# A change to a kernel

A Trainium2 kernel in raw Bass. Each change is traced through the code before it is run; then its result is given, and at the end why.

## The inputs

The reference program's inputs, by name, type and shape:

~~~text
L0_attn_hidden_states: float32 [8, 256, 256]
L0_attn_Wq: float32 [2048, 256]
L0_attn_Wk: float32 [2048, 256]
L0_attn_Wv: float32 [2048, 256]
L0_attn_Wg: float32 [2048, 256]
L0_attn_Wo: float32 [256, 2048]
L0_attn_Ws1: float32 [16, 256]
L0_attn_Ws2: float32 [1024, 16]
L0_attn_bs2: float32 [1024]
L0_attn_g_norm_weight: float32 [128]
L0_ffn_gate_W_packed: int32 [2048, 128]
L0_ffn_gate_scales: float32 [2048, 8]
L0_ffn_up_W_packed: int32 [2048, 128]
L0_ffn_up_scales: float32 [2048, 8]
L0_ffn_down_W_packed: int32 [256, 1024]
L0_ffn_down_scales: float32 [256, 64]
~~~

## The kernel

This version passes the check below. Parts that the changes do not touch are left out, as marked.

~~~python
from contextlib import ExitStack
import numpy as np
import concourse.bass as bass
from concourse import mybir
F32 = mybir.dt.float32
F32R = mybir.dt.float32r
F16 = mybir.dt.float16
I32 = mybir.dt.int32
ALU = mybir.AluOpType
ACT = mybir.ActivationFunctionType
AX_X = mybir.AxisListType.X
P = 128
B, T, D = 8, 256, 256
H, DK, DV, M = 16, 128, 128, 64
RANK = 16
MLP = 2048
HP = H // 2
BP = B // 2
TOK = 2 * T
KT = D // P
NT = TOK // P
NF = MLP // HP
EPS = 1e-5
CLAMP = 32.0
SCALE = DK ** -0.5
GELU_A, GELU_C = 0.044715, 0.7978845608028654
STEPS = HP * BP
GROUP = 32
SLOT_K = 3 * GROUP
W_VG, W_QK, W_GU, W_OD = range(4)
SC_SLOTS = {"A": (0, 1, 2, 3), "S": (4,), "K": (5,), "W": (6, 7, 8, 9), "E": (10,)}
SC_STEP = 11
def build(nc, x, w_qkvg, w_packed, w_scaled, w_slot, w_slot1, g_norm, rope_tab, out):
    with ExitStack() as ctx:
        def sb(name, shape, dt=F32):
            return ctx.enter_context(nc.sbuf_tensor(name, shape, dt))
        def sem(name):
            return ctx.enter_context(nc.semaphore(name))
# ... lines 39 to 48 left out
        scaled = sb("scaled", [P, 1280])
        ws2_raw = sb("ws2_raw", [SLOT_K, P])
        ws2 = sb("ws2", [SLOT_K, P], F32R)
        h1 = sb("h1", [SLOT_K, BP, TOK], F32R)
        gn = sb("gn", [P, 1])
        rope = sb("rope", [P, 2, T])
        mask_a = sb("mask_a", [P, 2, P])
        mask_w = sb("mask_w", [P, 2, P])
        ident = sb("ident", [P, P])
        esT = [sb(f"esT{i}", [P, TOK]) for i in range(2)]
        enzT = [sb(f"enzT{i}", [P, TOK]) for i in range(2)]
        esJ = sb("esJ", [P, NT, P])
        okz = sb("okz", [P, TOK])
        qkT = sb("qkT", [P, 4, TOK])
# ... lines 63 to 65 left out
        G = [sb(f"G{i}", [P, NT * 256]) for i in range(2)]
        th = [sb(f"th{i}", [P, 256]) for i in range(2)]
        At = [sb(f"At{i}", [P, 3, P]) for i in range(4)]
        Wt = [sb(f"Wt{i}", [P, 3, P]) for i in range(4)]
# ... lines 70 to 89 left out
        bank = [ctx.enter_context(nc.psum_tensor(f"bank{i}", [P, 512], F32)) for i in range(8)]
# ... lines 91 to 96 left out
        A_full, S_full, W_full, E_full = sem("A_full"), sem("S_full"), sem("W_full"), sem("E_full")
        ok_full, K_full, pT_full, o_full, ogT_full, out_full = (
            sem("ok_full"), sem("K_full"), sem("pT_full"), sem("o_full"), sem("ogT_full"), sem("out_full"))
        vg_full, qk_full, ffn_full = sem("vg_full"), sem("qk_full"), sem("ffn_full")
        xT_full, h1_full = sem("xT_full"), sem("h1_full")
        ws2_hi = sem("ws2_hi")
        scales_set, out_w, gn_half = sem("scales_set"), sem("out_w"), sem("gn_half")
        A_off, W_off, v_ready, gtanh, p_ready, osq_done = (
            sem("A_off"), sem("W_off"), sem("v_ready"), sem("gtanh"), sem("p_ready"), sem("osq_done"))
        ogT_hi, ff_sq, ff_tanh, inter_hi = sem("ogT_hi"), sem("ff_sq"), sem("ff_tanh"), sem("inter_hi")
        swapped, es_ready, J_ready, w_hi = sem("swapped"), sem("es_ready"), sem("J_ready"), sem("w_hi")
        xh_done, h1_done, ws1_hi = sem("xh_done"), sem("h1_done"), sem("ws1_hi")
        A_diag, W_diag, G_ready, okz_done, mx_done = (
            sem("A_diag"), sem("W_diag"), sem("G_ready"), sem("okz_done"), sem("mx_done"))
        rs_done, rs2_done, ms_done, msn_done, mse_done, scal_done = (
            sem("rs_done"), sem("rs2_done"), sem("ms_done"), sem("msn_done"),
            sem("mse_done"), sem("scal_done"))
        og_done, ogT_lo, acc_done, qe_ready = sem("og_done"), sem("ogT_lo"), sem("acc_done"), sem("qe_ready")
        ff_arg, ff_gelu, inter_done = sem("ff_arg"), sem("ff_gelu"), sem("inter_done")
        cos_done, sin_done, clip_done, scan_done, enz_ready = (
# ... lines 117 to 124 left out
        const_set, consts, ws1_lo, xpow_done = sem("const_set"), sem("consts"), sem("ws1_lo"), sem("xpow_done")
# ... lines 126 to 135 left out
        def wait(eng, s, value):
            if not isinstance(value, int) or value > 0:
                eng.wait_ge(s, value)
        def tokens(bp, tile=None):
            return slice(bp * TOK, (bp + 1) * TOK) if tile is None else slice(
                bp * TOK + tile * P, bp * TOK + (tile + 1) * P)
        def sc_bank(bp, kind, i=0):
            return sc[(SC_STEP * bp + SC_SLOTS[kind][i]) % 2]
        def each_stage(eng, stage):
            for bp in range(BP):
                stage(0, bp, bp == 0, False)
            with eng.Fori(1, HP - 1) as hp:
                for bp in range(BP):
                    stage(hp, bp, False, False)
            for bp in range(BP):
                stage(HP - 1, bp, False, bp == BP - 1)
        def three(pe, dst, stat, mov, start, stop):
            pe.matmul(dst, stat[0], mov[0], start=start, stop=False)
            pe.matmul(dst, stat[0], mov[1], start=False, stop=False)
            return pe.matmul(dst, stat[1], mov[0], start=False, stop=stop)
# ... lines 156 to 183 left out
        def _(pe):
            def project_vg(n, bp, hp, i, free):
                if i == 0:
                    wait(pe, w_lo, 4 * hp + W_VG + 1)
                if free:
                    pe.wait_ge(ff_gelu if i % 2 == 0 else inter_done, 2 * (n - 1) + i // 2 + 1)
                for k in range(KT):
                    mm = three(pe, pj[i][:, :], [a[:, k, tokens(bp, i)] for a in xhl],
                               [w[:, k, :] for w in wvg], k == 0, k == KT - 1)
                mm.then_inc(vg_full, 1)
            def project_qk(n, bp, hp, i):
                if i == 0:
                    wait(pe, w_lo, 4 * hp + W_QK + 1)
                pe.wait_ge(G_ready, 4 * n + i + 1)
                for k in range(KT):
                    mm = three(pe, pj[i][:, :], [w[:, k, i * P:(i + 1) * P] for w in wqk],
                               [a[:, k, tokens(bp)] for a in xhl], k == 0, k == KT - 1)
                mm.then_inc(qk_full, 1)
            def mlp_up(st, bp, hp, i):
                if i == 0:
                    wait(pe, w_lo, 4 * hp + W_GU + 1)
                pe.wait_ge(cos_done, 4 * st + i + 1)
                col = (i % 2 * 2 + i // 2) * P
                for k in range(KT):
                    mm = three(pe, pj[i][:, :], [w[:, k, col:col + P] for w in wgu],
                               [a[:, k, tokens(bp)] for a in xhl], k == 0, k == KT - 1)
                mm.then_inc(ffn_full, 1)
            def slot_scores(n, bp, hp):
                if bp == 0:
                    pe.wait_ge(ws2_lo, 4 * hp + 4)
                pe.matmul(sc_bank((bp - 1) % BP, "S")[:, :] if n is not None else sc[1][:, :],
                          ws2[:, :], h1[:, bp, :], start=True, stop=True).then_inc(S_full, 1)
            def slot_transpose(dst, src):
                for i in range(NT):
                    mm = pe.transpose(dst[:, i * P:(i + 1) * P], src[:, i * P:(i + 1) * P], ident[:, :])
                mm.then_inc(E_full, 1)
            def scores(st, bp, i, hp):
                h, b = i // 2, i % 2
                if b == 0:
                    pe.wait_ge(roped, 4 * st + 2 * h + 2)
                dst = sc_bank(bp, "A", i)
                t0 = b * T
                pe.matmul(dst[:, 0:T], qkT[:, 2 * h + 1, t0:t0 + P], qkT[:, 2 * h, t0:t0 + T],
                          start=True, stop=True)
                pe.matmul(dst[:, T:T + P], qkT[:, 2 * h + 1, t0 + P:t0 + T], qkT[:, 2 * h, t0 + P:t0 + T],
                          start=True, stop=True).then_inc(A_full, 1)
            def slot_reads(st):
                pe.wait_ge(A_off, 4 * st + 4)
                pe.wait_ge(J_ready, st + 1)
                for b in range(2):
                    c = b * T
                    halves = [(rg[0][h * M:(h + 1) * M, :], At[2 * h + b], slice(h * M, (h + 1) * M)) for h in range(2)]
                    for dst, a, m in halves:
                        pe.matmul(dst[:, c:c + T], esJ[:, 2 * b, m], a[:, 0:2, :].rearrange("p n t -> p (n t)"),
                                  start=True, stop=False)
                    for dst, a, m in halves:
                        mm = pe.matmul(dst[:, c + P:c + T], esJ[:, 2 * b + 1, m], a[:, 2, :], start=False, stop=True)
                mm.then_inc(ok_full, 1)
            def slot_rows(st, bp):
                pe.wait_ge(okz_done, st + 1)
                dst = sc_bank(bp, "K")
                for i in range(NT):
                    mm = pe.transpose(dst[:, i * P:(i + 1) * P], okz[:, i * P:(i + 1) * P], ident[:, :])
                mm.then_inc(K_full, 1)
            def slot_weights(st, bp, b):
                t0 = b * T
                pair = [(sc_bank(bp, "W", 2 * b + h), slice(h * M, (h + 1) * M)) for h in range(2)]
                for dst, g in pair:
                    pe.matmul(dst[:, 0:T], esT[bp % 2][g, t0:t0 + P], qe[g, t0:t0 + T], start=True, stop=True)
                for dst, g in pair:
                    mm = pe.matmul(dst[:, T:T + P], esT[bp % 2][g, t0 + P:t0 + T], qe[g, t0 + P:t0 + T],
                                   start=True, stop=True)
                mm.then_inc(W_full, 2)
            def values(st, bp, b):
                pe.wait_ge(W_off, 4 * st + 2 * b + 2)
                for h in range(2):
                    w = Wt[2 * b + h]
                    v0 = vS[bp % 2][:, 2 * b, h * DV:(h + 1) * DV]
                    v1 = vS[bp % 2][:, 2 * b + 1, h * DV:(h + 1) * DV]
                    c = h * DV
                    pe.matmul(rg[b][:, c:c + DV], w[:, 0, :], v0, start=True, stop=True)
                    c += 256
                    pe.matmul(rg[b][:, c:c + DV], w[:, 1, :], v0, start=True, stop=False)
                    mm = pe.matmul(rg[b][:, c:c + DV], w[:, 2, :], v1, start=False, stop=True)
                mm.then_inc(o_full, 1)
            def gated_transpose(done):
                pe.wait_ge(og_done, 2 * done)
                for h in range(2):
                    for i in range(NT):
                        mm = pe.transpose(rg[h][:, i * P:(i + 1) * P],
                                          og[:, i * 256 + h * DV:i * 256 + (h + 1) * DV], ident[:, :])
                    mm.then_inc(ogT_full, 1)
            def outputs(done, b, hp, free_okz):
# ... lines 277 to 281 left out
                elif free_okz is not None:
                    pe.wait_ge(okz_done, free_okz)
                for tt in range(2):
                    cols = slice((2 * b + tt) * P, (2 * b + tt + 1) * P)
# ... lines 286 to 291 left out
            def transpose_x(bp):
                pe.wait_ge(xn_done, bp + 1)
                for k in range(KT):
                    if bp == 1:
                        pe.wait_ge(xh_done, k + 1)
                        pe.wait_ge(xl_done, k + 1)
                    if bp == 2 and k == 0:
                        pe.wait_ge(h1_done, 4)
                        pe.wait_ge(h1_lo, 2)
                    if bp == 2 and k == 1:
                        pe.wait_ge(h1_done, 4)
                        pe.wait_ge(h1_lo, 2)
                    if bp == 3 and k == 0:
                        pe.wait_ge(okz_done, 1)
                    if bp == 3 and k == 1:
                        pe.wait_ge(qe_ready, 1)
                    for i in range(NT):
                        mm = pe.transpose(rg[k][:, i * P:(i + 1) * P], xn[bp][:, i, k::KT], ident[:, :])
                    mm.then_inc(xT_full, 1)
            def slot_inner(bp, dst):
# ... lines 312 to 316 left out
                mm.then_inc(h1_full, 1)
            pe.wait_ge(consts, 1)
            transpose_x(0)
            pe.wait_ge(ws1_lo, 1)
# ... lines 321 to 335 left out
            def stage(hp, bp, first, last):
# ... lines 337 to 340 left out
                for i in (0, 1):
                    if first and i == 1:
                        pe.wait_ge(clip_done, 1)
                    elif first or i == 1:
                        pe.wait_ge(J_ready, st + 1)
                    else:
                        pe.wait_ge(W_off, 4 * st)
                    scores(st, bp, i, hp)
                mlp_up(st, bp, hp, 0)
                mlp_up(st, bp, hp, 1)
                for i in (2, 3):
                    pe.wait_ge(A_off, 4 * st + i - 1)
                    scores(st, bp, i, hp)
                mlp_up(st, bp, hp, 2)
                mlp_up(st, bp, hp, 3)
                if not first:
                    gated_transpose(st)
                if not last:
                    pe.wait_ge(A_off, 4 * st + 3)
                    slot_scores(st, nbp, nhp)
                if not last:
                    project_vg(st + 1, nbp, nhp, 0, True)
                if first:
                    transpose_x(2)
                if not last:
# ... lines 366 to 379 left out
                if not last:
                    project_vg(st + 1, nbp, nhp, 3, True)
                pe.wait_ge(p_ready, st + 1)
                if first:
                    pe.wait_ge(h1_done, 6)
# ... lines 385 to 388 left out
                    mm = pe.transpose(rg[1][:, i * P:(i + 1) * P], sm[:, i * P:(i + 1) * P], ident[:, :])
                mm.then_inc(pT_full, 1)
                if not last:
                    project_qk(st + 1, nbp, nhp, 0)
                    project_qk(st + 1, nbp, nhp, 1)
                pe.wait_ge(qe_ready, st + 1)
                pe.wait_ge(A_off, 4 * st + 4)
                if not last:
                    pe.wait_ge(clip_done, st + 2)
                slot_weights(st, bp, 0)
                if not last:
                    project_qk(st + 1, nbp, nhp, 2)
                if first:
                    transpose_x(3)
                if not last:
                    project_qk(st + 1, nbp, nhp, 3)
                pe.wait_ge(W_off, 4 * st + 2)
                slot_weights(st, bp, 1)
                pe.wait_ge(v_ready, 4 * st + 4)
                if first:
                    slot_inner(3, rg[1])
                else:
                    pe.wait_ge(acc_done, 2 * st)
                values(st, bp, 0)
                if not last:
                    pe.wait_ge(es_ready, st + 2)
                    pe.wait_ge(W_off, 4 * st + 3)
                    slot_transpose(sc_bank(bp, "E", 0), esT[nbp % 2])
                if first:
                    pe.wait_ge(h1_done, 8)
                    pe.wait_ge(h1_lo, 4)
                values(st, bp, 1)
            each_stage(pe, stage)
# ... lines 422 to 425 left out
        def _(act):
            def split_hi(hp, which):
                if which == W_VG:
                    wait(act, vg_full, 16 * hp)
                    act.wait_ge(raw_in, 16 * hp + 16)
                    dst, src = wvg[0][:, :, :], raw_k[:, :, 512:1024]
                elif which == W_QK:
                    wait(act, qk_full, 16 * hp)
                    act.wait_ge(raw_in, 16 * hp + 16)
                    dst, src = wqk[0][:, :, :], raw_k[:, :, 0:512]
                elif which == W_GU:
                    wait(act, ffn_full, 16 * hp)
                    act.wait_ge(mlp_w, 2 * hp + 2)
                    dst, src = wgu[0][:, :, :], mlp_raw
                else:
                    wait(act, out_full, 8 * hp)
                    act.wait_ge(out_w, hp + 1)
                    act.wait_ge(down_w, 2 * hp + 2)
                    dst, src = wod[0][:, :, :].rearrange("p s c -> p (s c)"), od_raw
                act.activation(dst, src, ACT.Copy).then_inc(w_hi, 1)
            def prepare_scales(hp):
                act.wait_ge(scaled_in, 16 * hp + 16)
                act.activation(scaled[:, 0:512], scaled[:, 0:512], ACT.Copy, scale=2.0 ** 14)
                act.activation(scaled[:, 512:768], scaled[:, 512:768], ACT.Copy, scale=2.0 ** 13).then_inc(scales_set, 1)
            def prepare_out(hp):
                act.wait_ge(w_lo, 4 * hp + W_QK + 1)
                act.activation(od_raw[:, 0:512], scaled[:, 768:1280], ACT.Copy, scale=gn[:, 0:1]).then_inc(out_w, 1)
            def split_slot(hp):
                wait(act, S_full, BP * hp)
                act.wait_ge(ws2_in, 16 * hp + 16)
                act.activation(ws2[:, :], ws2_raw[:, :], ACT.Copy).then_inc(ws2_hi, 1)
            def copy_v(n, par, i):
                act.wait_ge(vg_full, 4 * n + i + 1)
                if i == 0:
                    wait(act, o_full, 2 * (n - 1))
                act.activation(vS[par][:, i, :], pj[i][:, 0:256], ACT.Copy).then_inc(v_ready, 1)
                wait(act, G_ready, 4 * n + i - 1)
                act.activation(th[i % 2][:, :], pj[i][:, 256:512], ACT.Tanh, scale=0.5).then_inc(gtanh, 1)
            def swap_halves(n, i):
                act.wait_ge(qk_full, 4 * n + i + 1)
                wait(act, roped, 4 * n + i - 1)
                act.activation(xs[i % 2][0:64, :], pj[i][64:128, :], ACT.Copy)
                act.activation(xs[i % 2][64:128, :], pj[i][0:64, :], ACT.Copy).then_inc(swapped, 1)
            def slot_exp(n, par):
                act.wait_ge(clip_done, n + 1)
                act.activation(esT[par][:, :], esT[par][:, :], ACT.Exp).then_inc(es_ready, 1)
            def copy_J(n, src):
                act.wait_ge(E_full, n + 1)
                wait(act, ok_full, n)
                act.activation(esJ[:, :, :].rearrange("p n m -> p (n m)"), src, ACT.Copy).then_inc(J_ready, 1)
            def softmax_exp(st, bp):
                act.wait_ge(mx_done, st + 1)
                wait(act, pT_full, st)
                wait(act, rs_done, st)
                src = sc_bank(bp, "K")
                for g in range(8):
                    c = slice(g * M, (g + 1) * M)
                    ins = act.activation(sm[:, c], src[:, c], ACT.Exp, bias=mx[:, g:g + 1], accum_out=ssum[:, g:g + 1])
                ins.then_inc(p_ready, 1)
            def off_diagonal(diag, done, dst, bp, kind, st, i, scale):
                act.wait_ge(diag, 4 * st + i + 1)
                act.activation(dst[i][:, 1, :], sc_bank(bp, kind, i)[:, P:2 * P], ACT.Copy,
                               scale=scale).then_inc(done, 1)
            def square_o(st, b):
                act.wait_ge(o_full, 2 * st + b + 1)
                wait(act, ms_done, 2 * st + b)
                act.activation(osq[:, :], rg[b][:, :], ACT.Square).then_inc(osq_done, 1)
            def gated_hi(done, h):
                act.wait_ge(ogT_full, 2 * (done - 1) + h + 1)
                wait(act, out_full, 2 * (done - 1))
                act.activation(ogT[0][h][:, :], rg[h][:, :], ACT.Copy).then_inc(ogT_hi, 1)
            def gate_square(st, e):
                act.wait_ge(ffn_full, 4 * st + 2 * e + 1)
                wait(act, inter_done, 2 * (st - 1) + e + 1)
                act.activation(ffa[e][:, :], pj[2 * e][:, :], ACT.Square,
                               scale=GELU_A ** 0.5).then_inc(ff_sq, 1)
            def gate_tanh(st, e):
                act.wait_ge(ff_arg, 2 * st + e + 1)
                act.activation(ffb[e][:, :], ffb[e][:, :], ACT.Tanh, scale=GELU_C).then_inc(ff_tanh, 1)
            def hidden_hi(st, e):
                act.wait_ge(inter_done, 2 * st + e + 1)
                wait(act, out_full, 2 * st)
                act.activation(inter[0][e][:, :], ffb[e][:, :], ACT.Copy).then_inc(inter_hi, 1)
            def x_hi(bp):
                for k in range(KT):
                    act.wait_ge(xT_full, KT * bp + k + 1)
                    act.activation(xh[:, k, tokens(bp)], rg[k][:, :], ACT.Copy).then_inc(xh_done, 1)
            def inner_copy(bp, src):
                act.wait_ge(h1_full, bp + 1)
                for g in range(2):
                    rows = slice(g * GROUP, g * GROUP + RANK)
                    act.activation(h1[rows, bp, :], src[rows, :], ACT.Copy).then_inc(h1_done, 1)
            act.wait_ge(ws1_in, 16)
            for k in range(KT):
                ins = act.activation(ws1_s[0][:, k, :], ws1[:, k, :], ACT.Copy)
            ins.then_inc(ws1_hi, 1)
            act.wait_ge(const_set, 4)
            split_hi(0, W_VG)
            x_hi(0)
# ... lines 525 to 533 left out
            act.wait_ge(const_in, 32)
            act.activation(gn[:, :], gn[:, :], ACT.Copy, scale=0.5).then_inc(gn_half, 1)
            act.wait_ge(gn_half, 1)
            prepare_out(0)
# ... lines 538 to 542 left out
            swap_halves(0, 2)
            inner_copy(1, rg[0])
            swap_halves(0, 3)
            def stage(hp, bp, first, last):
                st = 4 * hp + bp
                npar = (bp + 1) % 2
                a_args = (A_diag, A_off, At, bp, "A", st)
                w_args = (W_diag, W_off, Wt, bp, "W", st)
                more = not (isinstance(hp, int) and hp == HP - 1)
                off_diagonal(*a_args, 0, SCALE)
                off_diagonal(*a_args, 1, SCALE)
                gate_square(st, 0)
                gate_tanh(st, 0)
                if bp == 1:
                    split_hi(hp, W_OD)
                if bp == 3 and more:
                    split_hi(hp + 1, W_VG)
                off_diagonal(*a_args, 2, SCALE)
                off_diagonal(*a_args, 3, SCALE)
                gate_square(st, 1)
                if not first:
                    gated_hi(st, 0)
                    gated_hi(st, 1)
                gate_tanh(st, 1)
                if not last:
# ... lines 568 to 582 left out
                    copy_v(st + 1, npar, 3)
                hidden_hi(st, 0)
                hidden_hi(st, 1)
                if not last:
                    swap_halves(st + 1, 0)
                    swap_halves(st + 1, 1)
                off_diagonal(*w_args, 0, 1.0)
                off_diagonal(*w_args, 1, 1.0)
                if bp == 3 and more:
                    split_hi(hp + 1, W_GU)
                if bp == 2 and more:
                    split_slot(hp + 1)
                if first:
                    x_hi(3)
                if not last:
                    swap_halves(st + 1, 2)
                    swap_halves(st + 1, 3)
                off_diagonal(*w_args, 2, 1.0)
                off_diagonal(*w_args, 3, 1.0)
                if first:
                    inner_copy(3, rg[1])
                square_o(st, 0)
                if not last:
                    copy_J(st + 1, sc_bank(bp, "E", 0)[:, :])
                square_o(st, 1)
# ... lines 608 to 610 left out
        @block.vector
        def _(dve):
            cos = rope[:, 0, :].unsqueeze(1).to_broadcast([P, 2, T])
            sin = rope[:, 1, :].unsqueeze(1).to_broadcast([P, 2, T])
            def two(ap):
                return ap.rearrange("p (b t) -> p b t", b=2)
            def diagonal(full, done, dst, bp, kind, st, i, mask, used):
                dve.wait_ge(full, 4 * st + i + 1)
                wait(dve, *used)
                src = sc_bank(bp, kind, i)[:, 0:3 * P].rearrange("p (n t) -> p n t", n=3)
                dve.tensor_tensor(dst[i][:, 0:3:2, :], src[:, 0:3:2, :], mask[:, :, :], ALU.mult).then_inc(done, 1)
            def sum_squares(st, b):
                dve.wait_ge(osq_done, 2 * st + b + 1)
                wait(dve, msn_done, st)
                dve.tensor_reduce(ms[:, 4 * b:4 * b + 4], osq[:, :].rearrange("p (g d) -> p g d", g=4),
                                  AX_X, ALU.add).then_inc(ms_done, 1)
            def norm_arg(done):
                dve.wait_ge(ms_done, 2 * done)
                dve.wait_ge(rs2_done, done)
                wait(dve, mse_done, done - 1)
                dve.tensor_tensor(msn[:, :], ms[:, :], rs2[:, :], ALU.mult).then_inc(msn_done, 1)
                dve.wait_ge(msn_done, done)
                wait(dve, pow_done, done - 1)
                dve.tensor_scalar(mse[:, :], msn[:, :], 1.0 / DV, EPS, ALU.mult, ALU.add).then_inc(mse_done, 1)
            def gate_scale(done):
                dve.wait_ge(pow_done, done)
                wait(dve, og_done, 2 * (done - 1))
                dve.tensor_tensor(scal[:, :], rstd[:, :], rs[:, :], ALU.mult).then_inc(scal_done, 1)
                dve.wait_ge(scal_done, done)
                wait(dve, ogT_full, 2 * (done - 1))
            def gate_o(par, b):
                for q in range(4):
                    c = slice((4 * b + q) * P, (4 * b + q + 1) * P)
                    ins = dve.scalar_tensor_tensor(
                        out=og[:, c], in0=rg[b][:, q * P:(q + 1) * P], scalar=scal[:, 4 * b + q:4 * b + q + 1],
                        in1=G[par][:, c], op0=ALU.mult, op1=ALU.mult)
                ins.then_inc(og_done, 1)
            def gated_lo(done, h):
                dve.wait_ge(ogT_hi, 2 * (done - 1) + h + 1)
                wait(dve, out_full, 2 * (done - 1))
                dve.tensor_tensor(ogT[1][h][:, :], rg[h][:, :], ogT[0][h][:, :].bitcast(F32),
                                  ALU.subtract).then_inc(ogT_lo, 1)
            def clip(n, par, src):
                dve.wait_ge(S_full, n + 1)
                wait(dve, W_full, 4 * (n - 1))
                wait(dve, scan_done, 2 * (n - 1))
                dve.tensor_scalar(esT[par][:, :], src, CLAMP, -CLAMP, ALU.min, ALU.max).then_inc(clip_done, 1)
            def gate_g(n, par, i):
                dve.wait_ge(gtanh, 4 * n + i + 1)
                if i == 0:
                    wait(dve, og_done, 2 * (n - 1))
                dve.scalar_tensor_tensor(out=G[par][:, i * 256:(i + 1) * 256], in0=th[i % 2][:, :], scalar=1.0,
                                         in1=pj[i][:, 256:512], op0=ALU.add, op1=ALU.mult).then_inc(G_ready, 1)
            def cumulate(n, par):
                dve.wait_ge(es_ready, n + 1)
# ... lines 666 to 670 left out
            def invert(n, par, b):
                dve.wait_ge(scan_done, 2 * n + b + 1)
                c = slice(b * T, (b + 1) * T)
                dve.reciprocal(enzT[par][:, c], enzT[par][:, c]).then_inc(enz_ready, 1)
# ... lines 675 to 701 left out
            def gate_gelu(st, e):
                dve.wait_ge(ff_tanh, 2 * st + e + 1)
                dve.scalar_tensor_tensor(out=ffa[e][:, :], in0=ffb[e][:, :], scalar=1.0, in1=pj[2 * e][:, :],
                                         op0=ALU.add, op1=ALU.mult).then_inc(ff_gelu, 1)
            def hidden(st, e):
                dve.wait_ge(ff_gelu, 2 * st + e + 1)
                dve.wait_ge(ffn_full, 4 * st + 2 * e + 2)
                dve.tensor_tensor(ffb[e][:, :], pj[2 * e + 1][:, :], ffa[e][:, :], ALU.mult).then_inc(inter_done, 1)
            def slot_query(st, par):
                dve.wait_ge(pT_full, st + 1)
                wait(dve, W_full, 4 * st)
                dve.tensor_tensor(qe[:, :], rg[1][:, :], enzT[par][:, :], ALU.mult).then_inc(qe_ready, 1)
            def rope_cos(n, i):
                dve.wait_ge(swapped, 4 * n + i + 1)
                wait(dve, roped, 4 * n + i - 1)
                dve.tensor_tensor(two(ra[i % 2][:, :]), two(pj[i][:, :]), cos, ALU.mult).then_inc(cos_done, 1)
            def rope_sin(n, i):
                dve.tensor_tensor(two(xs[i % 2][:, :]), two(xs[i % 2][:, :]), sin, ALU.mult).then_inc(sin_done, 1)
# ... lines 720 to 737 left out
            def normalise(bp):
                dve.wait_ge(x_in[bp], 16)
                wait(dve, mv_done, NT * bp)
                wait(dve, xn_done, bp)
                for i in range(NT):
                    dve.bn_stats(bns[:, i, :], acc[:, bp * NT + i, :]).then_inc(bn_done, 1)
                for i in range(NT):
                    dve.wait_ge(bn_done, bp * NT + i + 1)
                    if i == 0 and bp:
                        dve.wait_ge(xpow_done, bp)
                    dve.bn_aggr(mv[:, i, :], bns[:, i, :]).then_inc(mv_done, 1)
                dve.wait_ge(mv_done, (bp + 1) * NT)
                dve.tensor_scalar(mse[:, 0:NT], mv[:, :, 1], EPS, None, ALU.add).then_inc(var_done, 1)
                dve.wait_ge(xpow_done, bp + 1)
                for i in range(NT):
                    ins = dve.tensor_scalar(xn[bp][:, i, :], acc[:, bp * NT + i, :], mv[:, i, 0:1],
                                            rstd[:, i:i + 1], ALU.subtract, ALU.mult)
                ins.then_inc(xn_done, 1)
            def x_lo(bp):
                for k in range(KT):
                    dve.wait_ge(xh_done, KT * bp + k + 1)
                    dve.tensor_tensor(xl[:, k, tokens(bp)], rg[k][:, :], xh[:, k, tokens(bp)].bitcast(F32),
                                      ALU.subtract).then_inc(xl_done, 1)
            def slot_lo(hp):
                rows = slice(GROUP, 2 * GROUP)
                dve.wait_ge(ws2_hi, hp + 1)
                dve.tensor_tensor(ws2[rows, :], ws2_raw[rows, :], ws2[rows, :].bitcast(F32),
                                   ALU.subtract).then_inc(ws2_lo, 4)
            def inner_lo(bp, src):
                dve.wait_ge(h1_done, 2 * bp + 2)
                dve.tensor_tensor(h1[2 * GROUP:2 * GROUP + RANK, bp, :], src[0:RANK, :],
                                  h1[0:RANK, bp, :].bitcast(F32), ALU.subtract).then_inc(h1_lo, 1)
# ... lines 770 to 790 left out
                if i == 2:
                    inner_lo(1, rg[0])
            def stage(hp, bp, first, last):
                st = 4 * hp + bp
                par, npar, pbp = bp % 2, (bp + 1) % 2, (bp - 1) % BP
                more = not (isinstance(hp, int) and hp == HP - 1)
                a_args = (A_full, A_diag, At, bp, "A", st)
                w_args = (W_full, W_diag, Wt, bp, "W", st)
                if bp == 3 and more:
                    slot_lo(hp + 1)
                diagonal(*a_args, 0, mask_a, (ok_full, st))
                if not first:
                    sum_squares(st - 1, 1)
                diagonal(*a_args, 1, mask_a, (ok_full, st))
                if first:
                    invert(0, 0, 0)
                else:
                    norm_arg(st)
                gate_arg(st, 0)
                if first:
                    invert(0, 0, 1)
                if not first:
                    gate_scale(st)
                    gate_o(npar, 0)
                diagonal(*a_args, 2, mask_a, (ok_full, st))
                if not first:
                    gate_o(npar, 1)
                gate_gelu(st, 0)
                diagonal(*a_args, 3, mask_a, (ok_full, st))
                hidden(st, 0)
                if first:
                    normalise(2)
                gate_arg(st, 1)
                if not first:
                    gated_lo(st, 0)
# ... lines 826 to 859 left out
                    normalise(3)
                if bp == 1 and more:
                    decode(hp + 1, 0)
                if not last:
                    rope_cos(st + 1, 0)
                    rope_sin(st + 1, 0)
                diagonal(*w_args, 0, mask_w, (o_full, 2 * st))
                diagonal(*w_args, 1, mask_w, (o_full, 2 * st))
                if not last:
                    rope_cos(st + 1, 1)
                    rope_sin(st + 1, 1)
                if first:
                    x_lo(3)
                if not last:
                    rope_cos(st + 1, 2)
                    rope_sin(st + 1, 2)
                diagonal(*w_args, 2, mask_w, (o_full, 2 * st))
                diagonal(*w_args, 3, mask_w, (o_full, 2 * st))
                if not last:
                    rope_cos(st + 1, 3)
                    rope_sin(st + 1, 3)
                if first:
                    inner_lo(3, rg[1])
                sum_squares(st, 0)
# ... lines 884 to 898 left out
        def _(pool):
            def split_lo(hp, which):
                pool.wait_ge(w_hi, 4 * hp + which + 1)
                if which == W_VG:
                    dst, src, hi = wvg[1][:, :, :], raw_k[:, :, 512:1024], wvg[0][:, :, :]
                elif which == W_QK:
                    dst, src, hi = wqk[1][:, :, :], raw_k[:, :, 0:512], wqk[0][:, :, :]
                elif which == W_GU:
                    dst, src, hi = wgu[1][:, :, :], mlp_raw, wgu[0][:, :, :]
                else:
                    dst, src, hi = (wod[1][:, :, :].rearrange("p s c -> p (s c)"), od_raw,
                                    wod[0][:, :, :].rearrange("p s c -> p (s c)"))
                pool.tensor_tensor(dst, src, hi.bitcast(F32), ALU.subtract).then_inc(w_lo, 1)
            def dequantise(hp, which):
                halves = packed[:, :].bitcast(F16).rearrange("p (n two) -> p n two", two=2)
                pool.wait_ge(code_step, 5 * hp + 5)
                pool.wait_ge(scales_set, hp + 1)
                if which == W_GU:
                    pool.wait_ge(w_lo, 4 * hp + W_QK + 1)
                    for k in range(KT):
                        pool.tensor_tensor(mlp_raw[:, k, :], halves[:, 0:512, k], scaled[:, 0:512],
                                           ALU.mult).then_inc(mlp_w, 1)
                else:
                    for e in range(2):
                        pool.tensor_tensor(od_raw[:, 512 + e * D:512 + (e + 1) * D], halves[:, 512:768, e],
                                           scaled[:, 512:768], ALU.mult).then_inc(down_w, 1)
            def rotate(n, i):
                pool.wait_ge(cos_done, 4 * n + i + 1)
                pool.wait_ge(sin_done, 4 * n + i + 1)
                wait(pool, A_full, 4 * n)
                pool.tensor_tensor(qkT[:, i, :], ra[i % 2][:, :], xs[i % 2][:, :], ALU.add).then_inc(roped, 1)
            def norm_pow(done):
                pool.wait_ge(mse_done, done)
                wait(pool, scal_done, done - 1)
                pool.tensor_tensor(rstd[:, :], mse[:, :], mhalf[:, :], ALU.pow).then_inc(pow_done, 1)
            def hidden_lo(st, e):
                pool.wait_ge(inter_hi, 2 * st + e + 1)
                pool.tensor_tensor(inter[1][e][:, :], ffb[e][:, :], inter[0][e][:, :].bitcast(F32),
                                   ALU.subtract).then_inc(inter_lo, 1)
            pool.memset(mhalf[:, :], -0.5)
            pool.memset(ident[:, :], 0.0)
            pool.memset(mask_a[:, :, :], SCALE).then_inc(const_set, 1)
            pool.memset(mask_w[:, :, :], 1.0).then_inc(const_set, 1)
            pool.memset(h1[0:2 * GROUP, :, :].bitcast(F32), 1.0).then_inc(const_set, 1)
            pool.wait_ge(const_set, 3)
            pool.memset(h1[2 * GROUP:, :, :].bitcast(F32), 0.0).then_inc(const_set, 1)
            pool.wait_ge(const_set, 4)
            pool.affine_select(out=ident[:, :], in_=ident[:, :], compare_op=ALU.not_equal, fill=1.0, base=0,
                               pattern=[[-1, P]], channel_multiplier=1)
            for m in (mask_a, mask_w):
                ins = pool.affine_select(out=m[:, :, :], in_=m[:, :, :], compare_op=ALU.is_ge, fill=0.0, base=0,
                                         pattern=[[0, 2], [1, P]], channel_multiplier=-1)
            ins.then_inc(consts, 1)
            def x_pow(bp):
                pool.wait_ge(var_done, bp + 1)
                if bp:
                    pool.wait_ge(xn_done, bp)
                pool.tensor_tensor(rstd[:, 0:NT], mse[:, 0:NT], mhalf[:, 0:NT], ALU.pow).then_inc(xpow_done, 1)
            x_pow(0)
# ... lines 958 to 965 left out
            split_lo(0, W_GU)
            rotate(0, 2)
            rotate(0, 3)
            def stage(hp, bp, first, last):
                st = 4 * hp + bp
                more = not (isinstance(hp, int) and hp == HP - 1)
                if first:
                    x_pow(2)
                else:
                    norm_pow(st)
                if bp == 1:
                    dequantise(hp, W_OD)
                    split_lo(hp, W_OD)
                if bp == 3 and more:
                    split_lo(hp + 1, W_VG)
                    split_lo(hp + 1, W_QK)
                if first:
                    x_pow(3)
                if bp == 3 and more:
                    dequantise(hp + 1, W_GU)
                hidden_lo(st, 0)
                hidden_lo(st, 1)
                if not last:
                    for i in range(4):
                        rotate(st + 1, i)
                        if i == 1 and bp == 3 and more:
                            split_lo(hp + 1, W_GU)
            each_stage(pool, stage)
            norm_pow(STEPS)
def lay_out(a):
    c = np.ascontiguousarray
    def heads(w):
        return w.reshape(HP, 2, P, P, KT).transpose(0, 3, 4, 1, 2)
    q, k, v, g = (heads(a[f"L0_attn_{n}"]) for n in ("Wq", "Wk", "Wv", "Wg"))
    qk = np.stack([q, k], axis=4).reshape(HP, P, KT, 512)
    vg = np.stack([v, g], axis=3).reshape(HP, P, KT, 512)
    qkvg = np.concatenate([qk, vg], axis=3).reshape(HP, P, KT * 1024)
    def units(w):
        return w.reshape(HP, P, 2, w.shape[1]).transpose(0, 3, 2, 1).reshape(HP, w.shape[1], 2 * P)
    down = a["L0_ffn_down_W_packed"].reshape(D, HP, P).transpose(1, 2, 0)
    packed = np.concatenate([units(a["L0_ffn_gate_W_packed"]), units(a["L0_ffn_up_W_packed"]), down], axis=2)
    rep = P // (D // 32)
    gs, us = (np.repeat(units(a[f"L0_ffn_{n}_scales"]), rep, axis=1) for n in ("gate", "up"))
    ds = np.repeat(a["L0_ffn_down_scales"].reshape(D, HP, 8).transpose(1, 2, 0), rep, axis=1)
    wo = a["L0_attn_Wo"].reshape(D, HP, 2, P).transpose(1, 3, 2, 0).reshape(HP, P, 2 * D)
    scaled = np.concatenate([gs, us, ds, wo], axis=2)
    slot = np.zeros((HP, SLOT_K, P), a["L0_attn_Ws2"].dtype)
    slot1 = np.zeros((P, KT, P), a["L0_attn_Ws1"].dtype)
    for g in range(0, SLOT_K, GROUP):
        slot[:, g:g + RANK] = a["L0_attn_Ws2"].reshape(HP, P, RANK).transpose(0, 2, 1)
        slot[:, g + RANK] = a["L0_attn_bs2"].reshape(HP, P)
        slot1[:, :, g:g + RANK] = a["L0_attn_Ws1"].reshape(RANK, P, KT).transpose(1, 2, 0)
    return {"x": c(a["L0_attn_hidden_states"]), "w_qkvg": c(qkvg), "w_packed": c(packed), "w_scaled": c(scaled),
            "w_slot": c(slot), "w_slot1": slot1, "g_norm": c(a["L0_attn_g_norm_weight"].reshape(P, 1))}
# ... lines 1020 to 1025 left out
def kernel(**inputs):
# ... lines 1027 to 1031 left out
    args = [nc.dram_tensor(f"in_{n}", a.shape, mybir.dt.from_np(a.dtype), kind="ExternalInput").ap()
            for n, a in arrays.items()]
    out = nc.dram_tensor("out_0", (B, T, D), F32, kind="ExternalOutput").ap()
# ... lines 1035 to 1038 left out
~~~

## The check

Each version is built for the chip and then run in the instruction-level simulator with its race detector on. The run must end, and the outputs must be finite and agree with the reference within bounds. A version can fail by a data race, a semaphore race, a deadlock, NaN or inf, wrong values, a read of memory that it has not written, or a refusal by the build. The simulator fills memory that was never written with NaN and refuses most reads of bytes that still belong to an earlier tile.

## Change 1, to the kernel above

~~~diff
--- before.py
+++ after.py
@@ -52,8 +52,7 @@
         h1 = sb("h1", [SLOT_K, BP, TOK], F32R)
         gn = sb("gn", [P, 1])
         rope = sb("rope", [P, 2, T])
-        mask_a = sb("mask_a", [P, 2, P])
-        mask_w = sb("mask_w", [P, 2, P])
+        mask = sb("mask", [P, 2, P])
         ident = sb("ident", [P, P])
         esT = [sb(f"esT{i}", [P, TOK]) for i in range(2)]
         enzT = [sb(f"enzT{i}", [P, TOK]) for i in range(2)]
@@ -101,13 +100,13 @@
         xT_full, h1_full = sem("xT_full"), sem("h1_full")
         ws2_hi = sem("ws2_hi")
         scales_set, out_w, gn_half = sem("scales_set"), sem("out_w"), sem("gn_half")
-        A_off, W_off, v_ready, gtanh, p_ready, osq_done = (
-            sem("A_off"), sem("W_off"), sem("v_ready"), sem("gtanh"), sem("p_ready"), sem("osq_done"))
+        A_out, W_out, v_ready, gtanh, p_ready, osq_done = (
+            sem("A_out"), sem("W_out"), sem("v_ready"), sem("gtanh"), sem("p_ready"), sem("osq_done"))
         ogT_hi, ff_sq, ff_tanh, inter_hi = sem("ogT_hi"), sem("ff_sq"), sem("ff_tanh"), sem("inter_hi")
         swapped, es_ready, J_ready, w_hi = sem("swapped"), sem("es_ready"), sem("J_ready"), sem("w_hi")
         xh_done, h1_done, ws1_hi = sem("xh_done"), sem("h1_done"), sem("ws1_hi")
-        A_diag, W_diag, G_ready, okz_done, mx_done = (
-            sem("A_diag"), sem("W_diag"), sem("G_ready"), sem("okz_done"), sem("mx_done"))
+        A_masked, W_masked, G_ready, okz_done, mx_done = (
+            sem("A_masked"), sem("W_masked"), sem("G_ready"), sem("okz_done"), sem("mx_done"))
         rs_done, rs2_done, ms_done, msn_done, mse_done, scal_done = (
             sem("rs_done"), sem("rs2_done"), sem("ms_done"), sem("msn_done"),
             sem("mse_done"), sem("scal_done"))
@@ -228,7 +227,7 @@
                 pe.matmul(dst[:, T:T + P], qkT[:, 2 * h + 1, t0 + P:t0 + T], qkT[:, 2 * h, t0 + P:t0 + T],
                           start=True, stop=True).then_inc(A_full, 1)
             def slot_reads(st):
-                pe.wait_ge(A_off, 4 * st + 4)
+                pe.wait_ge(A_masked, 4 * st + 4)
                 pe.wait_ge(J_ready, st + 1)
                 for b in range(2):
                     c = b * T
@@ -255,7 +254,7 @@
                                    start=True, stop=True)
                 mm.then_inc(W_full, 2)
             def values(st, bp, b):
-                pe.wait_ge(W_off, 4 * st + 2 * b + 2)
+                pe.wait_ge(W_masked, 4 * st + 2 * b + 2)
                 for h in range(2):
                     w = Wt[2 * b + h]
                     v0 = vS[bp % 2][:, 2 * b, h * DV:(h + 1) * DV]
@@ -344,19 +343,19 @@
                     elif first or i == 1:
                         pe.wait_ge(J_ready, st + 1)
                     else:
-                        pe.wait_ge(W_off, 4 * st)
+                        pe.wait_ge(W_out, 4 * st)
                     scores(st, bp, i, hp)
                 mlp_up(st, bp, hp, 0)
                 mlp_up(st, bp, hp, 1)
                 for i in (2, 3):
-                    pe.wait_ge(A_off, 4 * st + i - 1)
+                    pe.wait_ge(A_out, 4 * st + i - 1)
                     scores(st, bp, i, hp)
                 mlp_up(st, bp, hp, 2)
                 mlp_up(st, bp, hp, 3)
                 if not first:
                     gated_transpose(st)
                 if not last:
-                    pe.wait_ge(A_off, 4 * st + 3)
+                    pe.wait_ge(A_out, 4 * st + 3)
                     slot_scores(st, nbp, nhp)
                 if not last:
                     project_vg(st + 1, nbp, nhp, 0, True)
@@ -392,7 +391,7 @@
                     project_qk(st + 1, nbp, nhp, 0)
                     project_qk(st + 1, nbp, nhp, 1)
                 pe.wait_ge(qe_ready, st + 1)
-                pe.wait_ge(A_off, 4 * st + 4)
+                pe.wait_ge(A_out, 4 * st + 4)
                 if not last:
                     pe.wait_ge(clip_done, st + 2)
                 slot_weights(st, bp, 0)
@@ -402,7 +401,7 @@
                     transpose_x(3)
                 if not last:
                     project_qk(st + 1, nbp, nhp, 3)
-                pe.wait_ge(W_off, 4 * st + 2)
+                pe.wait_ge(W_out, 4 * st + 2)
                 slot_weights(st, bp, 1)
                 pe.wait_ge(v_ready, 4 * st + 4)
                 if first:
@@ -412,7 +411,7 @@
                 values(st, bp, 0)
                 if not last:
                     pe.wait_ge(es_ready, st + 2)
-                    pe.wait_ge(W_off, 4 * st + 3)
+                    pe.wait_ge(W_out, 4 * st + 3)
                     slot_transpose(sc_bank(bp, "E", 0), esT[nbp % 2])
                 if first:
                     pe.wait_ge(h1_done, 8)
@@ -482,10 +481,11 @@
                     c = slice(g * M, (g + 1) * M)
                     ins = act.activation(sm[:, c], src[:, c], ACT.Exp, bias=mx[:, g:g + 1], accum_out=ssum[:, g:g + 1])
                 ins.then_inc(p_ready, 1)
-            def off_diagonal(diag, done, dst, bp, kind, st, i, scale):
-                act.wait_ge(diag, 4 * st + i + 1)
-                act.activation(dst[i][:, 1, :], sc_bank(bp, kind, i)[:, P:2 * P], ACT.Copy,
-                               scale=scale).then_inc(done, 1)
+            def evacuate(full, done, dst, bp, kind, st, used, i, scale):
+                act.wait_ge(full, 4 * st + i + 1)
+                wait(act, *used)
+                act.activation(dst[i][:, :, :].rearrange("p n t -> p (n t)"), sc_bank(bp, kind, i)[:, 0:3 * P],
+                               ACT.Copy, scale=scale).then_inc(done, 1)
             def square_o(st, b):
                 act.wait_ge(o_full, 2 * st + b + 1)
                 wait(act, ms_done, 2 * st + b)
@@ -546,19 +546,19 @@
             def stage(hp, bp, first, last):
                 st = 4 * hp + bp
                 npar = (bp + 1) % 2
-                a_args = (A_diag, A_off, At, bp, "A", st)
-                w_args = (W_diag, W_off, Wt, bp, "W", st)
+                a_args = (A_full, A_out, At, bp, "A", st, (ok_full, st))
+                w_args = (W_full, W_out, Wt, bp, "W", st, (o_full, 2 * st))
                 more = not (isinstance(hp, int) and hp == HP - 1)
-                off_diagonal(*a_args, 0, SCALE)
-                off_diagonal(*a_args, 1, SCALE)
+                evacuate(*a_args, 0, SCALE)
+                evacuate(*a_args, 1, SCALE)
                 gate_square(st, 0)
                 gate_tanh(st, 0)
                 if bp == 1:
                     split_hi(hp, W_OD)
                 if bp == 3 and more:
                     split_hi(hp + 1, W_VG)
-                off_diagonal(*a_args, 2, SCALE)
-                off_diagonal(*a_args, 3, SCALE)
+                evacuate(*a_args, 2, SCALE)
+                evacuate(*a_args, 3, SCALE)
                 gate_square(st, 1)
                 if not first:
                     gated_hi(st, 0)
@@ -586,8 +586,8 @@
                 if not last:
                     swap_halves(st + 1, 0)
                     swap_halves(st + 1, 1)
-                off_diagonal(*w_args, 0, 1.0)
-                off_diagonal(*w_args, 1, 1.0)
+                evacuate(*w_args, 0, 1.0)
+                evacuate(*w_args, 1, 1.0)
                 if bp == 3 and more:
                     split_hi(hp + 1, W_GU)
                 if bp == 2 and more:
@@ -597,8 +597,8 @@
                 if not last:
                     swap_halves(st + 1, 2)
                     swap_halves(st + 1, 3)
-                off_diagonal(*w_args, 2, 1.0)
-                off_diagonal(*w_args, 3, 1.0)
+                evacuate(*w_args, 2, 1.0)
+                evacuate(*w_args, 3, 1.0)
                 if first:
                     inner_copy(3, rg[1])
                 square_o(st, 0)
@@ -614,11 +614,6 @@
             sin = rope[:, 1, :].unsqueeze(1).to_broadcast([P, 2, T])
             def two(ap):
                 return ap.rearrange("p (b t) -> p b t", b=2)
-            def diagonal(full, done, dst, bp, kind, st, i, mask, used):
-                dve.wait_ge(full, 4 * st + i + 1)
-                wait(dve, *used)
-                src = sc_bank(bp, kind, i)[:, 0:3 * P].rearrange("p (n t) -> p n t", n=3)
-                dve.tensor_tensor(dst[i][:, 0:3:2, :], src[:, 0:3:2, :], mask[:, :, :], ALU.mult).then_inc(done, 1)
             def sum_squares(st, b):
                 dve.wait_ge(osq_done, 2 * st + b + 1)
                 wait(dve, msn_done, st)
@@ -794,14 +789,10 @@
                 st = 4 * hp + bp
                 par, npar, pbp = bp % 2, (bp + 1) % 2, (bp - 1) % BP
                 more = not (isinstance(hp, int) and hp == HP - 1)
-                a_args = (A_full, A_diag, At, bp, "A", st)
-                w_args = (W_full, W_diag, Wt, bp, "W", st)
                 if bp == 3 and more:
                     slot_lo(hp + 1)
-                diagonal(*a_args, 0, mask_a, (ok_full, st))
                 if not first:
                     sum_squares(st - 1, 1)
-                diagonal(*a_args, 1, mask_a, (ok_full, st))
                 if first:
                     invert(0, 0, 0)
                 else:
@@ -812,11 +803,9 @@
                 if not first:
                     gate_scale(st)
                     gate_o(npar, 0)
-                diagonal(*a_args, 2, mask_a, (ok_full, st))
                 if not first:
                     gate_o(npar, 1)
                 gate_gelu(st, 0)
-                diagonal(*a_args, 3, mask_a, (ok_full, st))
                 hidden(st, 0)
                 if first:
                     normalise(2)
@@ -863,8 +852,6 @@
                 if not last:
                     rope_cos(st + 1, 0)
                     rope_sin(st + 1, 0)
-                diagonal(*w_args, 0, mask_w, (o_full, 2 * st))
-                diagonal(*w_args, 1, mask_w, (o_full, 2 * st))
                 if not last:
                     rope_cos(st + 1, 1)
                     rope_sin(st + 1, 1)
@@ -873,8 +860,6 @@
                 if not last:
                     rope_cos(st + 1, 2)
                     rope_sin(st + 1, 2)
-                diagonal(*w_args, 2, mask_w, (o_full, 2 * st))
-                diagonal(*w_args, 3, mask_w, (o_full, 2 * st))
                 if not last:
                     rope_cos(st + 1, 3)
                     rope_sin(st + 1, 3)
@@ -936,19 +921,20 @@
                 pool.tensor_tensor(inter[1][e][:, :], ffb[e][:, :], inter[0][e][:, :].bitcast(F32),
                                    ALU.subtract).then_inc(inter_lo, 1)
             pool.memset(mhalf[:, :], -0.5)
-            pool.memset(ident[:, :], 0.0)
-            pool.memset(mask_a[:, :, :], SCALE).then_inc(const_set, 1)
-            pool.memset(mask_w[:, :, :], 1.0).then_inc(const_set, 1)
+            pool.memset(ident[:, :], 0.0).then_inc(const_set, 1)
+            pool.memset(mask[:, :, :], 1.0).then_inc(const_set, 1)
             pool.memset(h1[0:2 * GROUP, :, :].bitcast(F32), 1.0).then_inc(const_set, 1)
             pool.wait_ge(const_set, 3)
             pool.memset(h1[2 * GROUP:, :, :].bitcast(F32), 0.0).then_inc(const_set, 1)
             pool.wait_ge(const_set, 4)
             pool.affine_select(out=ident[:, :], in_=ident[:, :], compare_op=ALU.not_equal, fill=1.0, base=0,
                                pattern=[[-1, P]], channel_multiplier=1)
-            for m in (mask_a, mask_w):
-                ins = pool.affine_select(out=m[:, :, :], in_=m[:, :, :], compare_op=ALU.is_ge, fill=0.0, base=0,
-                                         pattern=[[0, 2], [1, P]], channel_multiplier=-1)
-            ins.then_inc(consts, 1)
+            pool.affine_select(out=mask[:, :, :], in_=mask[:, :, :], compare_op=ALU.is_ge, fill=0.0, base=0,
+                               pattern=[[0, 2], [1, P]], channel_multiplier=-1).then_inc(consts, 1)
+            def causal(full, done, dst, st, i):
+                pool.wait_ge(full, 4 * st + i + 1)
+                tiles = dst[i][:, 0:3:2, :]
+                pool.tensor_tensor(tiles, tiles, mask[:, :, :], ALU.mult).then_inc(done, 1)
             def x_pow(bp):
                 pool.wait_ge(var_done, bp + 1)
                 if bp:
@@ -969,10 +955,16 @@
             def stage(hp, bp, first, last):
                 st = 4 * hp + bp
                 more = not (isinstance(hp, int) and hp == HP - 1)
+                a_args = (A_out, A_masked, At, st)
+                w_args = (W_out, W_masked, Wt, st)
                 if first:
                     x_pow(2)
-                else:
+                causal(*a_args, 0)
+                causal(*a_args, 1)
+                if not first:
                     norm_pow(st)
+                causal(*a_args, 2)
+                causal(*a_args, 3)
                 if bp == 1:
                     dequantise(hp, W_OD)
                     split_lo(hp, W_OD)
@@ -986,10 +978,19 @@
                 hidden_lo(st, 0)
                 hidden_lo(st, 1)
                 if not last:
-                    for i in range(4):
-                        rotate(st + 1, i)
-                        if i == 1 and bp == 3 and more:
-                            split_lo(hp + 1, W_GU)
+                    rotate(st + 1, 0)
+                causal(*w_args, 0)
+                causal(*w_args, 1)
+                if not last:
+                    rotate(st + 1, 1)
+                if bp == 3 and more:
+                    split_lo(hp + 1, W_GU)
+                if not last:
+                    rotate(st + 1, 2)
+                causal(*w_args, 2)
+                causal(*w_args, 3)
+                if not last:
+                    rotate(st + 1, 3)
             each_stage(pool, stage)
             norm_pow(STEPS)
 def lay_out(a):
~~~

### Trace

1. Hunks in order.
 - `mask_a` and `mask_w` become one `mask` [P, 2, P], which shrinks SBUF.
 - Semaphores `A_off`, `W_off`, `A_diag`, `W_diag` become `A_out`, `W_out`, `A_masked`, `W_masked`.
 - PE: `slot_reads` and `values` wait on the masked counts. Waits that free banks `sc` use the out counts.
 - ACT: `off_diagonal` (128 columns) becomes `evacuate` (columns 0:384 into all of `dst[i]`), waiting on `A_full`/`W_full` and on `ok_full`/`o_full`.
 - DVE: `diagonal` and its eight calls per stage go.
 - Pool constants: `ident` gains a `const_set` increment, one mask memset goes, and one `affine_select` carries `consts`.
 - Pool: new `causal` multiplies tiles 0 and 2 of `At`/`Wt` in place by `mask`. Two calls precede `norm_pow`, two follow it ahead of `dequantise(hp, W_OD)`, and four sit among the rotates.

2. Constants. Is the `const_set` total still 4? The increments are `ident`, `mask`, h1 low and h1 high: 1+1+1+1 = 4. `pool.wait_ge(const_set, 3)` now covers the first three, and ACT's wait for 4 is met. `mask` is read by `causal` after `A_out`, which follows ACT, `A_full`, PE and PE's `pe.wait_ge(consts, 1)`. The chain orders the mask write before that read.

3. Arithmetic. `evacuate` scales A by `SCALE` and W by 1.0; `causal` multiplies by 1 or 0. The old product was score times `SCALE` or 0. The results match. The source columns 0:T and T:T+P are all written by `scores` and `slot_weights`, so nothing unwritten is read among the 384.

4. Engine legality. `causal` has only SBUF operands (`At`, `Wt`, `mask`), which suits Pool; the Trainium skill states that GpSimd cannot touch PSUM. The PSUM read is on ACT, which may read it. The in-place output uses the same access pattern as its input, element on element.

5. Reuse of `At` and `Wt`. Could ACT overwrite `At[i]` while PE still reads it? `wait(act, *used)` with `(ok_full, st)` requires `slot_reads` of stage st-1 to be finished. For `Wt`, `(o_full, 2 * st)` requires both `values` calls of st-1. Both close it, and Pool's write precedes those matmuls through `A_masked`/`W_masked`.

6. Banks, using `(11*bp + slot) % 2`.
 - A slots 0 and 2 share a bank: `scores` 2 waits `A_out >= 4*st+1`. `scores` 3 waits 4*st+2.
 - S (slot 4) follows slot 2 under 4*st+3. W slots 6 and 7 follow `clip_done`, `p_ready` and 4*st+4.
 - W slots 8 and 9 follow `W_out >= 4*st+2`. E (slot 10) follows 4*st+3.
 - The next stage's slot 11 shares slot 9's bank and waits `W_out >= 4*(st+1)`.
 
 The DVE no longer reads these tiles, so ACT's count alone suffices.

7. Waits removed with `diagonal`. ACT no longer trails the DVE by `A_diag`. Its other writes have their own guards: `osq` by `ms_done`, `ffa` by `inter_done`, `xs` by `roped`, `vS` by `o_full`. No printed write loses its order. The DVE part at lines 826 to 859 is left out and not judged.

8. Stage 0, walked for progress.
 - Pool starts at `x_pow(2)`, which needs `var_done >= 3` from `normalise(2)`. That sits on the DVE after `hidden(0, 0)`, which needs `ff_tanh`, `ff_gelu` and `ffn_full`.
 - ACT evacuates A0 and A1, then does `gate_square` and `gate_tanh`. With bp = 0 no `split_hi` intervenes. A2 and A3 follow. None of these wait for Pool's stage-0 work.
 - Pool then masks A0 to A3, `A_masked` reaches 4, and `slot_reads` can pass that wait.

9. The W part of a stage. Pool runs rotate 0, W0, W1, rotate 1, rotate 2, W2, W3, rotate 3. ACT runs swaps 0 and 1, W0, W1, swaps 2 and 3, W2, W3. Swap 2 needs `roped >= 4n+1` (rotate 0) and swap 3 needs 4n+2 (rotate 1). W0 and W1 precede both on ACT, so Pool reaches rotate 1. At bp = 3, `split_lo(hp + 1, W_GU)` needs ACT's GU split, which follows W1 on ACT. No cycle lies in this part.

10. Stage 1 (hp = 0, bp = 1, st = 1). Is Pool's new place for `causal` compatible with ACT's order?
 - ACT's order is `evacuate` 0, `evacuate` 1, `gate_square(1, 0)`, `gate_tanh(1, 0)`, then `if bp == 1: split_hi(hp, W_OD)`, and only then `evacuate` 2 and 3.
 - `split_hi(0, W_OD)` waits `act.wait_ge(down_w, 2 * hp + 2)`, that is `down_w >= 2`.
 - `down_w` is incremented only in the `else` branch of Pool's `dequantise`, once per `e`, two per call. The printed call with `W_OD` is in Pool's stage at bp = 1.
 - Pool's order is now `causal` 0, `causal` 1, `norm_pow(1)`, `causal` 2, `causal` 3, then `dequantise(0, W_OD)`.
 - `causal` 2 waits `A_out >= 4*1 + 2 + 1 = 7`.

11. The count of `A_out` then. Stage 0 gives 4; `evacuate` 0 and 1 of stage 1 give 6. The seventh comes from `evacuate` 2, which sits behind `split_hi` on ACT. ACT therefore stands at `down_w >= 2` with `down_w` at 0, while Pool stands at `A_out >= 7` with `A_out` at 6. Each engine's sequencer takes its instructions in program order, so neither can skip past its wait.

12. Can another increment break it? Pool lines 958 to 965 are left out. They precede `split_lo(0, W_GU)`, and the stage itself supplies W_OD for every hp, with `split_lo(hp, W_OD)` right after; an extra prologue call is not assumed. In the version before, Pool went from `norm_pow` straight to `dequantise`, so `down_w` rose without needing A2. The new calls inserted the dependency. The rest stalls behind: PE's `slot_reads` lacks `A_masked >= 8` and `slot_scores` lacks `A_out >= 7`.

13. Same question for bp = 3. `split_hi(hp + 1, W_VG)` also precedes `evacuate` 2, but it waits only `vg_full` and `raw_in`, neither of which Pool's printed stage increments. That place closes, and it lies after the stall in any case.

14. Weighing. Masking, banks, buffer reuse and constant counts hold in the printed lines. The circular wait between ACT and Pool at hp = 0, bp = 1 does not depend on timing and is met on every schedule. The forecast is a deadlock in the second stage.

Verdict before the run: it deadlocks (chance of passing: 3 in 100).

### Result

The version deadlocked.

~~~text
DeadlockException: Deadlock detected!
simulate(): machine quiescent with 10 timeline(s) still parked — deadlock:
  Core 0: PL waits for ACT, ACT waits for PL.
  The program has branches, so an instruction said to be still to come may never run.
  Core 0: PL is stuck at I-6010 (TensorTensor, kernel.py:937): A_out (Sem130) is 6 and must be >= 7. ACT I-3144 (Activation, kernel.py:487) would add 1, but comes 2 instructions after I-3141, where ACT is stuck; 41 more instructions would add to it.
  Core 0: ACT is stuck at I-3141 (Activation, kernel.py:444): down_w (Sem179) is 0 and must be >= 2. PL I-6015 (TensorTensor, kernel.py:908) would add 1, but comes 3 instructions after I-6010, where PL is stuck; 5 more instructions would add to it.
  Core 0: SP is stuck at I-73 (EventSemaphore, just before kernel.py:173): w_lo (Sem183) is 3 and must be >= 4. PL I-6018 (TensorTensor, kernel.py:896) would add 1, but comes 5 instructions after I-6010, where PL is stuck; 8 more instructions would add to it.
  Core 0: PE is stuck at I-465 (Matmult, kernel.py:213): A_out (Sem130) is 6 and must be >= 7. ACT I-3144 (Activation, kernel.py:487) would add 1, but comes 2 instructions after I-3141, where ACT is stuck; 41 mo
~~~

## Trying a fix

Steps 10 and 11 already found this fault. PL's line is `causal` 2, with `A_out` at 6 of 7; ACT's is `split_hi(0, W_OD)`, with `down_w` at 0 of 2. The repair must put `dequantise(hp, W_OD)` ahead of `causal` 2 on Pool, as `evacuate` 2 follows `split_hi`.

~~~diff
--- before.py
+++ after.py
@@ -964,9 +964,9 @@
                 if not first:
                     norm_pow(st)
-                causal(*a_args, 2)
-                causal(*a_args, 3)
                 if bp == 1:
                     dequantise(hp, W_OD)
                     split_lo(hp, W_OD)
+                causal(*a_args, 2)
+                causal(*a_args, 3)
                 if bp == 3 and more:
                     split_lo(hp + 1, W_VG)
~~~

Pool now raises `down_w` after `norm_pow(1)`, whose inputs need no `evacuate` 2. ACT then passes `split_hi`, which also feeds `split_lo`, and reaches `evacuate` 2 and 3. Counts and space stay unchanged. The risk is a race hidden by the stall, since the DVE no longer waits on `A_full` and some of its waits are left out. The printed chains cover those orders, so a pass is likely. Chance of passing: 87 in 100.

The patched version passed the check.

The pass confirms that the circular wait is gone, in the simulator; the patched version was not run on a chip. The patch cures the fault. It gives up masking tiles 2 and 3 ahead of the W_OD work at bp = 1. "The repair must put `dequantise(hp, W_OD)` ahead" is too strong: ACT's `evacuate` 2 and 3 could instead precede `split_hi`. The message shows PE already past `scores` 2 and 3, at `slot_scores`, so those two copies had their input. "The printed chains cover those orders" guesses at left-out DVE waits.

## Why change 1 failed

The rule comes from the code and the message: each engine stops at its first unmet wait, so two in-order streams deadlock when the increment that each one waits for lies behind the other's unmet wait. The old kernel had the same ACT order, but Pool went from `norm_pow(st)` to `dequantise` with no wait on ACT's score copies. A chip would hang too; the Trainium skill's page on debugging hangs names unsatisfiable semaphore waits as a cause.

The trace in hindsight. The verdict before the run was right. Steps 10 and 11 decided it, and both hold. Step 12's remark that `slot_scores` lacks `A_out >= 7` also matches PE's stuck wait.

Step 12 rested partly on the left-out Pool lines 958 to 965, assuming no extra prologue call; the message's `down_w` of 0 settles that. Step 7 left the DVE's unprinted part of the stage unjudged. The patched version passes with the masking, banks and constant counts of steps 2 to 6 unchanged, which settles those doubts for the simulator only. No second fault showed.

To carry over. When a change inserts waiting work into one engine's in-order stream, list what that engine signals later, and check that the engine being waited on does not need one of those signals, directly or through another engine, before its own increment, at each conditional stage such as bp = 1.
